# A change to a kernel

A Trainium2 kernel in raw Bass. Each change is traced through the code before it is run; then its result is given, and at the end why.

## The inputs

From the reference program:

~~~python
kernel_name = 'mk_flamingo_gated_d2_seqx_r4_9dbcd0'
~~~

The reference program's inputs, by name, type and shape:

~~~text
x: float32 [8, 512, 256]
ctx_1024: float32 [8, 512, 256]
g_xattn: float32 [2]
g_ffn: float32 [2]
L0_xattn_gamma_media: float32 [256]
L0_xattn_beta_media: float32 [256]
L0_xattn_gamma_lat: float32 [256]
L0_xattn_beta_lat: float32 [256]
L0_xattn_Wq: float32 [256, 1024]
L0_xattn_bq: float32 [1024]
L0_xattn_Wkv: float32 [256, 2048]
L0_xattn_bkv: float32 [2048]
L0_xattn_Wo: float32 [1024, 256]
L0_xattn_bo: float32 [256]
L0_ffn_Wg: float32 [256, 16]
L0_ffn_w1: float32 [16, 256, 1024]
L0_ffn_w2: float32 [16, 1024, 256]
L1_xattn_w_q: float32 [256, 256]
L1_xattn_w_k: float32 [256, 256]
L1_xattn_w_v: float32 [256, 256]
L1_xattn_w_o: float32 [256, 256]
L1_ffn_gate_w: float32 [8, 256]
L1_ffn_gate_bias: float32 [8]
L1_ffn_w1: float32 [8, 512, 256]
L1_ffn_w2: float32 [8, 256, 512]
L1_ffn_w3: float32 [8, 512, 256]
L1_ffn_sw1: float32 [512, 256]
L1_ffn_sw2: float32 [256, 512]
L1_ffn_sw3: float32 [512, 256]
~~~

## The kernel

This version passes the check below. Parts that the changes do not touch are left out, as marked.

~~~python
from contextlib import ExitStack
import numpy as np
import concourse.bass as bass
from concourse import mybir
ALU = mybir.AluOpType
ACT = mybir.ActivationFunctionType
AX = mybir.AxisListType
F32 = mybir.dt.float32
F32R = mybir.dt.float32r
I32 = mybir.dt.int32
P = 128
B, S, D = 8, 512, 256
TB = S // P
NT = B * TB
DC = D // P
BANK = 512
# ... lines 17 to 19 left out
KV0 = 2 * S
KT0 = KV0 // P
def mm3(pe, out, l_hi, l_lo, r_hi, r_lo, start, stop):
    pe.matmul(out, l_hi, r_hi, start=start, stop=False)
    pe.matmul(out, l_hi, r_lo, start=False, stop=False)
    return pe.matmul(out, l_lo, r_hi, start=False, stop=stop)
def known(v, value):
    return isinstance(v, int) and v == value
def flat(ap):
    n = len(ap.shape) - 1
    names = "abcd"[:n]
    return ap.rearrange(f"p {' '.join(names)} -> p ({' '.join(names)})") if n > 1 else ap
# ... lines 32 to 38 stand in the diff
        def sem(name):
            return ctx.enter_context(nc.semaphore("a_" + name))
        w_stage = sb("w_stage", [P, 2, 2, DC, DH0])
        wqk = [sb("wqk_hi", [P, 2, 2, DC, DH0], F32R), sb("wqk_lo", [P, 2, 2, DC, DH0], F32R)]
        wv = [sb("wv_hi", [P, DC, INNER], F32R), sb("wv_lo", [P, DC, INNER], F32R)]
        wo = [sb("wo_hi", [P, H0, D], F32R), sb("wo_lo", [P, H0, D], F32R)]
        cols = sb("cols", [P, 4, DC])
# ... lines 46 to 59 left out
        zero = sb("zero", [P, 1024])
# ... lines 61 to 71 left out
        pj = ctx.enter_context(nc.psum_tensor("a_pj", [P, 2, BANK], F32))
# ... lines 73 to 75 left out
        cleared = sem("cleared")
        w_load = [sem("w_load_A"), sem("w_load_B")]
# ... lines 78 to 82 left out
        set_up = sem("set_up")
# ... lines 84 to 94 left out
        max_done = sem("max_done")
# ... lines 96 to 121 left out
        def at(v4, i):
# ... lines 123 to 156 left out
        def _(sp):
            dma = nc.sync.dma_start
            with nc.allow_non_contiguous_dma(reason="columns of biases, once"):
                for i, a in enumerate((gm, bm, gl, bl)):
                    dma(cols[:, i, :], a.rearrange("(c p) -> p c", p=P)).then_inc(loaded, 16)
                dma(bias[:, :, 0], bq_d.rearrange("(h p) -> p h", p=P)).then_inc(loaded, 16)
                dma(bias[:, :, 1], bkv_d[0:INNER].rearrange("(h p) -> p h", p=P)).then_inc(loaded, 16)
                dma(bias[:, :, 2], bkv_d[INNER:].rearrange("(h p) -> p h", p=P)).then_inc(loaded, 16)
            dma(tbo[:], bo_d.rearrange("(o d) -> o d", o=1).to_broadcast([P, D])).then_inc(loaded, 16)
            dma(tg[:, 0:2], g_x.rearrange("(o d) -> o d", o=1).to_broadcast([P, 2])).then_inc(loaded, 16)
            dma(tg[:, 2:4], g_f.rearrange("(o d) -> o d", o=1).to_broadcast([P, 2])).then_inc(loaded, 16)
            dma(prob[:, 0:2, :], wv_v).then_inc(loaded, 16)
            dma(prob[:, 2:4, :].rearrange("p a (h n) -> p (a h) n", n=D), wo_v).then_inc(loaded, 16)
            def load_tokens(b):
                dma(x_in[:, 0:TB, :], at(cv, b)).then_inc(x_load, 16)
                dma(x_in[:, TB:, :], at(xv, b)).then_inc(x_load, 16)
            def load_w(n, h, par):
                dma(w_stage[:, par, 0], at(wq_v, h)).then_inc(w_load[par], 16)
                dma(w_stage[:, par, 1], at(wk_v, h)).then_inc(w_load[par], 16)
# ... lines 176 to 179 left out
            load_w(2, 2, 0)
            sp.wait_ge(w_split, 2)
            load_w(3, 3, 1)
            sp.wait_ge(set_up, 1)
# ... lines 184 to 189 stand in the diff
                    dma(at(x1v, b - 1), x_acc[:]).then_inc(stored, 16)
                last = known(b, B - 1)
                if not last:
                    sp.wait_ge(acc_init, b + 1)
# ... lines 194 to 200 left out
            batch(0)
            with sp.Fori(1, B - 1) as b:
                batch(b)
            batch(B - 1)
# ... lines 205 to 211 stand in the diff
            for i, value in enumerate((-0.5, EPS, DH0 ** -0.5, 0.0)):
                g.memset(consts[:, i:i + 1], value).then_inc(consts_set, 1)
            def const(i, shape):
                return consts[:, i:i + 1].to_broadcast(shape)
            def split_w(n, par, after):
                pool.wait_ge(w_load[par], after)
# ... lines 218 to 220 left out
                g.tensor_tensor(q, q, const(2, [P, DC * DH0]), ALU.mult).then_inc(w_step, 1)
# ... lines 222 to 225 left out
            def inverse_std(b):
# ... lines 227 to 230 left out
                g.tensor_tensor(vtmp[:], lat, lat, ALU.mult).then_inc(ln_step, 1)
                pool.wait_ge(ln_step, 5 * b + 2)
                g.tensor_tensor(vtmp[:], vtmp[:], flat(mv[:, TB:, 1:2]), ALU.mult).then_inc(ln_step, 1)
# ... lines 234 to 238 left out
                g.tensor_tensor(lat, lat, vtmp[:], ALU.mult).then_inc(rstd_ready, 1)
# ... lines 240 to 255 left out
        def _(act):
            a = nc.scalar.activation
            act.wait_ge(loaded, 16 * N_CONST)
            a(tg[:], tg[:], ACT.Tanh).then_inc(big_hi, 1)
            a(flat(wv[0][:]), flat(prob[:, 0:2, :]), ACT.Copy).then_inc(big_hi, 1)
            a(flat(wo[0][:]), flat(prob[:, 2:4, :]), ACT.Copy).then_inc(big_hi, 1)
            def use_bank(use, u, bank, n, par):
                kind, j = use
                src = pj[:, bank, :]
# ... lines 265 to 269 left out
                if kind == "qk":
                    i = min(j, 1)
                    a(qk_dst(0, j, 1 - par), src, ACT.Identity, bias=qk_bias[:, 1 - par, i:i + 1]).then_inc(hi_done, 1)
                elif kind == "v":
                    a(flat(v[0][:, 2 * j:2 * j + 2, :]), src, ACT.Copy).then_inc(hi_done, 1)
                elif kind == "pro":
                    c, half = j % 2, j // 2
                    a(kvT[0][:, c, half * S:(half + 1) * S], src, ACT.Identity,
                      bias=cols[:, 2 * half + 1, c:c + 1], scale=cols[:, 2 * half, c:c + 1]).then_inc(hi_done, 1)
                else:
                    a(inv_row[:], src, ACT.Copy).then_inc(inv_row_done, 1)
            def prob_high(n, qt):
                for half in range(2):
                    act.wait_ge(t_full, 8 * n + 2 * qt + half + 1)
                    a(pT[0][:, 4 * half:4 * half + 4, qt * P:(qt + 1) * P],
                      ps_t[:, half, :].rearrange("p (k q) -> p k q", k=4), ACT.Copy).then_inc(t_hi, 1)
            def exp(n, qt, par):
                act.wait_ge(max_done, 4 * n + qt + 1)
# ... lines 288 to 329 left out
        def _(dve):
            ve = nc.vector
            def lo(out, ps, hi_ap, bias_ap=None):
                if bias_ap is None:
                    return ve.tensor_tensor(out, ps, hi_ap.bitcast(F32), ALU.subtract)
                return ve.scalar_tensor_tensor(out, ps, bias_ap, hi_ap.bitcast(F32), ALU.add, ALU.subtract)
            def use_bank(use, u, k, bank, n, par, b):
                kind, j = use
                src = pj[:, bank, :]
# ... lines 339 to 342 left out
                if kind == "qk":
                    i = min(j, 1)
                    lo(qk_dst(1, j, 1 - par), src, qk_dst(0, j, 1 - par), qk_bias[:, 1 - par, i:i + 1]).then_inc(pj_out, 1)
                elif kind == "v":
                    lo(flat(v[1][:, 2 * j:2 * j + 2, :]), src, flat(v[0][:, 2 * j:2 * j + 2, :])).then_inc(pj_out, 1)
                elif kind == "pro":
                    c, half = j % 2, j // 2
                    ve.tensor_scalar(src, src, cols[:, 2 * half, c:c + 1],
                                     cols[:, 2 * half + 1, c:c + 1], ALU.mult, ALU.add).then_inc(affine_done, 1)
                    dve.wait_ge(affine_done, 4 * b + j + 1)
                    span = slice(half * S, (half + 1) * S)
                    lo(kvT[1][:, c, span], src, kvT[0][:, c, span]).then_inc(pj_out, 1)
                elif kind == "out":
# ... lines 356 to 358 left out
                    part = flat(x_acc[:, 2 * j:2 * j + 2, :])
                    ve.scalar_tensor_tensor(part, src, tg[:, 0:1], part, ALU.mult, ALU.add).then_inc(pj_out, 1)
                else:
                    dve.wait_ge(inv_row_done, n)
                    dve.wait_ge(pj_full, u + 2)
                    ve.tensor_tensor(o_norm[:], pj[:, 1 - bank, :], inv_row[:], ALU.mult).then_inc(pj_out, 2)
# ... lines 365 to 368 left out
            def prob_low(n, qt):
                for half in range(2):
                    dve.wait_ge(t_hi, 8 * n + 2 * qt + half + 1)
                    dst = pT[1][:, 4 * half:4 * half + 4, qt * P:(qt + 1) * P]
                    src = pT[0][:, 4 * half:4 * half + 4, qt * P:(qt + 1) * P]
                    lo(dst, ps_t[:, half, :].rearrange("p (k q) -> p k q", k=4), src).then_inc(t_out, 1)
# ... lines 375 to 473 left out
        def _(pe):
# ... lines 475 to 493 left out
            def use_bank(use, u, bank, n, par, b, hp, between=None):
                kind, j = use
                dst = pj[:, bank, :]
# ... lines 497 to 508 left out
                elif kind == "v":
                    for kt in (2 * j, 2 * j + 1):
                        for c in range(DC):
                            two = slice(hp * 256, hp * 256 + 256) if isinstance(hp, int) else bass.ds(hp * 256, 256)
# ... lines 513 to 515 left out
                elif kind == "pro":
                    c, half = j % 2, j // 2
# ... lines 518 to 612 left out
def normalise_and_score(nc, name, x_dram, wg_d, E, K, z, logits):
    with ExitStack() as ctx:
        def sb(n, shape, dt=F32):
            return ctx.enter_context(nc.sbuf_tensor(name + n, shape, dt))
        def sem(n):
            return ctx.enter_context(nc.semaphore(name + n))
# ... lines 619 to 630 left out
        def pairs(batch):
# ... lines 632 to 658 left out
        def _(pe):
            t_ = nc.tensor
# ... lines 661 to 683 left out
        def _(dve):
            ve = nc.vector
            def measure(b, i, par):
                dve.wait_ge(x_load[par], 16 * i + 16)
                if b >= 2:
                    dve.wait_ge(z_ready, TB * (b - 1))
                statistics(dve, ve, x[:, b], stats[:, par], mv[:, par], var[:, par], TB, b, bn_done, aggr_done, stats_ready)
# ... lines 691 to 738 left out
def layer0_route(nc, x1_dram, wg_d, K, tg, z, row_i, route_row, route_w):
    with ExitStack() as ctx:
        def sb(name, shape, dt=F32):
            return ctx.enter_context(nc.sbuf_tensor("r_" + name, shape, dt))
        def sem(name):
            return ctx.enter_context(nc.semaphore("r_" + name))
# ... lines 745 to 786 left out
def layer0_experts(nc, z, row_i, d_in, w1_d, w2_d, d_out, K):
    with ExitStack() as ctx:
        def sb(name, shape, dt=F32):
            return ctx.enter_context(nc.sbuf_tensor("e_" + name, shape, dt))
        def sem(name):
            return ctx.enter_context(nc.semaphore("e_" + name))
        def psum(name, banks):
            return ctx.enter_context(nc.psum_tensor("e_" + name, [P, banks, BANK], F32))
# ... lines 795 to 798 left out
        rows = sb("rows", [P, 2, CT0, D])
# ... lines 800 to 823 left out
        def _(sp):
            def load_w1(e, par):
                nc.sync.dma_start(w1_in[:, par], e_at(w1_v, e)).then_inc(w1_load[par], 16)
            def step(e, i, par):
# ... lines 828 to 832 left out
                nc.sync.dma_start(rows[:, par], e_at(in_v, e)).then_inc(row_load[par], 16)
# ... lines 834 to 864 left out
        def _(act):
            a = nc.scalar.activation
            def split_w1(e, i, par):
# ... lines 868 to 870 left out
                a(flat(w1[0][:, par]), flat(w1_in[:, par]), ACT.Copy).then_inc(w1_hi, 1)
            def split_w2(e, i, par):
# ... lines 873 to 875 left out
                a(flat(w2[0][:, par]), flat(w2_in[:, par]), ACT.Copy).then_inc(w2_hi, 1)
            def rows_hi(e, par):
                act.wait_ge(t_full, e + 1)
                a(flat(rT[0][:, par]), ps_t[:, 0, :], ACT.Copy).then_inc(t_hi, 1)
# ... lines 880 to 893 left out
        def _(dve):
# ... lines 895 to 903 left out
            def step(e, i, par):
                for j in range(HB):
                    dve.wait_ge(h_hi, HB * e + j + 1)
                    part = slice(2 * j, 2 * j + 2)
# ... lines 908 to 919 left out
        def _(pe):
            t_ = nc.tensor
# ... lines 922 to 961 left out
H1, DH1 = 16, 16
PAIRS = H1 // 2
KT1 = S // P
VW = 66
AHEAD = 4
STEPS = B * PAIRS
def layer1_attention(nc, x1_dram, ctx_d, wqT_d, wkT_d, wvT_d, woT_d, route_row, route_w, d_out, tg, x3_dram, qk_dram, K):
    with ExitStack() as ctx:
        def sb(name, shape, dt=F32):
            return ctx.enter_context(nc.sbuf_tensor("c_" + name, shape, dt))
        def sem(name):
            return ctx.enter_context(nc.semaphore("c_" + name))
        prob = sb("prob", [P, KT1, 2, S])
# ... lines 975 to 981 stand in the diff
        c_in = sb("c_in", [P, TB, D])
        stats, mv = sb("stats", [P, TB, 6]), sb("mv", [P, TB, 2])
        var, rstd = sb("var", [P, TB]), sb("rstd", [P, TB])
        cT = [sb("cT_hi", [P, DC, S], F32R), sb("cT_lo", [P, DC, S], F32R)]
        yT = [sb("yT_hi", [P, DC, S], F32R), sb("yT_lo", [P, DC, S], F32R)]
# ... lines 987 to 993 stand in the diff
        max_rows = [sb("max_hi", [4, 2, S], F32R), sb("max_lo", [4, 2, S], F32R)]
        pT = [sb("pT_hi", [P, KT1 - 1, 2, S], F32R), sb("pT_lo", [P, KT1 - 1, 2, S], F32R)]
        zero_col = sb("zero_col", [P, 1])
        o_raw = sb("o_raw", [VW, 2, S])
        o_inv, o_parts = sb("o_inv", [P, 2, TB, 2]), sb("o_parts", [P, 2, TB, 2, 2 * DH1])
        o_q = sb("o_q", [P, TB, D])
        oT = [sb("oT_hi", [P, DC, S], F32R), sb("oT_lo", [P, DC, S], F32R)]
        ps_m = ctx.enter_context(nc.psum_tensor("c_max", [P, 2, BANK], F32))
        ps_s = ctx.enter_context(nc.psum_tensor("c_scores", [P, 2, BANK], F32))
        ps_v = ctx.enter_context(nc.psum_tensor("c_values", [P, 2, BANK], F32))
        ps_x = ctx.enter_context(nc.psum_tensor("c_side", [P, 2, BANK], F32))
        w_load, w_hi, w_lo, set_up, cleared = (sem(n) for n in ("w_load", "w_hi", "w_lo", "set_up", "cleared"))
# ... lines 1006 to 1008 left out
        staged = sem("staged")
        rows_set = [sem(f"rows_set{i}") for i in range(4)]
        m_full, max_done = sem("m_full"), sem("max_done")
# ... lines 1012 to 1029 left out
        TURN = {name: j for j, name in enumerate(names)}
        HIGH = {name: j for j, name in enumerate(name for name in names if name[0] in ("ctx", "k", "v", "y", "q", "back", "max"))}
        def side(name):
            return ps_x[:, TURN[name] % 2, :]
        STAGED = {name: j for j, name in enumerate(name for name in names if name[0] in "qk")}
        def v_place(b, kt, part):
            window = v_cols[:, b % 2, kt]
            return bass.AP(tensor=window.tensor, offset=window.offset + DH1 * part, ap=[window.ap[0], [2 * VW, PAIRS], [VW + 2 * DH1, 2], [1, DH1]])
        def per_head(two_tiles, t):
# ... lines 1039 to 1044 stand in the diff
            dma = nc.sync.dma_start
            def load_x(b):
                dma(x[:, b % 4], xv[:, b]).then_inc(x_load, 16)
            def load_ctx(b):
                dma(c_in[:], cv[:, b]).then_inc(c_load, 16)
# ... lines 1050 to 1076 stand in the diff
                for odd in range(2):
                    for part in range(2):
                        at = 64 * odd + 32 + part
                        dma(q_rows[at:at + 1, pairs].bitcast(F32), max_rows[part][2 * odd:2 * odd + 2, g % 2].bitcast(F32)).then_inc(max_set[g % 2], 16)
# ... lines 1081 to 1091 stand in the diff
            keep("k", 1, 0)
            sp.wait_ge(x_full, TURN["ctx", 1, 0] + 1)
# ... lines 1094 to 1101 stand in the diff
            load_ctx(2)
            keep("k", 0, 1)
            keep("k", 1, 1)
            set_max(0)
            for b in range(B):
                more, soon = b + 1 < B, b + 2 < B
                if b:
                    set_rows(3, b)
                    if more:
                        keep("k", 1, b + 1)
                set_max(4 * b + 1)
                if more:
                    keep("q", 0, b + 1)
                    keep("q", 1, b + 1)
# ... lines 1116 to 1137 left out
        def _(pool):
# ... lines 1139 to 1144 left out
            def add_experts(b, t):
# ... lines 1146 to 1149 left out
                g.tensor_tensor(y[:, t], y[:, t], route_w[:, k:k + 1].to_broadcast([P, D]), ALU.mult).then_inc(weighed, 1)
                pool.wait_ge(weighed, k + 1)
                g.tensor_tensor(x[:, b % 4, t], x[:, b % 4, t], y[:, t], ALU.add).then_inc(x2_done, 1)
            def inverse_std(b):
# ... lines 1154 to 1156 left out
                g.tensor_tensor(rstd[:], var[:], K.neg_half[:].to_broadcast([P, TB]), ALU.pow).then_inc(rstd_ready, 1)
                pool.wait_ge(rstd_ready, b + 1)
                g.tensor_tensor(nb[:], flat(mv[:, :, 0:1]), rstd[:], ALU.mult).then_inc(scaled, 1)
                pool.wait_ge(scaled, b + 1)
                g.tensor_tensor(nb[:], zero_col[:].to_broadcast([P, TB]), nb[:], ALU.subtract).then_inc(negated, 1)
            def prob_low(n, kt):
                pool.wait_ge(hi_act, 3 * n + kt)
                g.tensor_tensor(flat(pT[1][:, kt - 1]), flat(prob[:, kt]), flat(pT[0][:, kt - 1]).bitcast(F32), ALU.subtract).then_inc(lo_pool, 1)
# ... lines 1165 to 1171 stand in the diff
            inverse_std(0)
            for t in range(TB):
                fetch(1, t)
            for t in range(TB):
                add_experts(1, t)
            inverse_std(1)
            for n in range(STEPS):
                b, s = n // PAIRS, n % PAIRS
# ... lines 1180 to 1193 left out
        def _(act):
            a = nc.scalar.activation
            def side_high(name, dst):
                act.wait_ge(x_full, TURN[name] + 1)
                a(dst, side(name), ACT.Copy).then_inc(x_hi, 1)
            def turn_high(kind, c, b):
                side_high((kind, c, b), (cT if kind == "ctx" else yT)[0][:, c])
# ... lines 1201 to 1207 stand in the diff
                    act.wait_ge(values_done, 3 * PAIRS * (b - 1))
                act.wait_ge(x_full, TURN["v", i, b] + 1)
                src = side(("v", i, b))
                a(v_place(b, 2 * i, 0), per_head(src, 0), ACT.Copy)
                a(v_place(b, 2 * i + 1, 0), per_head(src, 1), ACT.Copy).then_inc(x_hi, 1)
            def back_high(c, b):
                side_high(("back", c, b), oT[0][:, c])
            def max_high(g):
# ... lines 1216 to 1219 left out
                a(max_rows[0][:, g % 2], side(name)[0:4], ACT.Copy).then_inc(x_hi, 1)
            def normalise(b):
                act.wait_ge(negated, b + 1)
                for t in range(TB):
                    a(y[:, t], x[:, b % 4, t], ACT.Identity, bias=nb[:, t:t + 1], scale=rstd[:, t:t + 1]).then_inc(y_ready, 1)
# ... lines 1225 to 1231 left out
            def prob_high(n, kt):
# ... lines 1233 to 1235 left out
                a(flat(pT[0][:, kt - 1]), flat(prob[:, kt]), ACT.Copy).then_inc(hi_act, 1)
            def copy_sums(f):
                act.wait_ge(values_done, 3 * f + 3)
                if f >= 2:
# ... lines 1240 to 1253 stand in the diff
            turn_high("y", 0, 0)
            turn_high("y", 1, 0)
            project_high("q", 0, 0)
            project_high("q", 1, 0)
            turn_high("ctx", 0, 1)
            turn_high("ctx", 1, 1)
            project_high("k", 0, 1)
            project_high("k", 1, 1)
            max_high(0)
# ... lines 1263 to 1269 stand in the diff
                exp(n, 0)
                if n >= 2:
                    copy_sums(n - 2)
                if s == 5 and soon:
# ... lines 1274 to 1303 left out
        def _(dve):
            ve = nc.vector
            def lo(out, value, hi):
                return ve.tensor_tensor(out, value, hi.bitcast(F32), ALU.subtract)
            def turn_low(kind, c, b):
                name = (kind, c, b)
                dve.wait_ge(x_hi, HIGH[name] + 1)
                both = cT if kind == "ctx" else yT
                lo(both[1][:, c], side(name), both[0][:, c]).then_inc(x_out, 1)
            def project_low(kind, c, b):
                name = (kind, c, b)
                dve.wait_ge(x_hi, HIGH[name] + 1)
                lo(stage[:, 1], side(name), stage[:, 0]).then_inc(x_out, 1)
            def value_low(i, b):
                dve.wait_ge(x_hi, HIGH["v", i, b] + 1)
                src = side(("v", i, b))
                lo(v_place(b, 2 * i, 1), per_head(src, 0), v_place(b, 2 * i, 0))
                lo(v_place(b, 2 * i + 1, 1), per_head(src, 1), v_place(b, 2 * i + 1, 0)).then_inc(x_out, 1)
            def back_low(c, b):
                name = ("back", c, b)
                dve.wait_ge(x_hi, HIGH[name] + 1)
                lo(oT[1][:, c], side(name), oT[0][:, c]).then_inc(x_out, 1)
            def maximum(n, qt):
                g = n // 2
                dve.wait_ge(m_full, TB * n + qt + 1)
# ... lines 1329 to 1335 stand in the diff
                lo(max_rows[1][:, g % 2], side(name)[0:4], max_rows[0][:, g % 2]).then_inc(x_out, 1)
            def finish(i, b):
                f = 8 * b + i
                name = ("fin", i, b)
                src = turned(side(name))
                dve.wait_ge(x_full, TURN[name] + 1)
                ve.reciprocal(o_inv[:, i % 2], src[:, :, 64:66]).then_inc(fin_step, 1)
                dve.wait_ge(fin_step, 2 * f + 1)
                inverse = o_inv[:, i % 2].rearrange("p t (h o) -> p t h o", o=1).to_broadcast([P, TB, 2, 2 * DH1])
                ve.tensor_tensor(o_parts[:, i % 2], src[:, :, 0:64].rearrange("p t (h e) -> p t h e", h=2), inverse, ALU.mult).then_inc(fin_step, 1)
                dve.wait_ge(fin_step, 2 * f + 2)
                parts = o_parts[:, i % 2].rearrange("p t h (s d) -> p t h d s", s=2)
                ve.tensor_reduce(o_q[:, :, 32 * i:32 * i + 32].rearrange("p t (h d) -> p t h d", h=2), parts, AX.X, ALU.add).then_inc(x_out, 1)
            def project_out(i, b):
                name = ("out", i, b)
                dve.wait_ge(x_full, TURN[name] + 1)
                part = flat(x[:, b % 4, 2 * i:2 * i + 2])
                ve.scalar_tensor_tensor(part, side(name), tg[:, 1:2], part, ALU.mult, ALU.add).then_inc(x_out, 1)
            def measure(b):
# ... lines 1355 to 1380 stand in the diff
            turn_low("y", 1, 0)
            project_low("q", 0, 0)
            project_low("q", 1, 0)
# ... lines 1384 to 1393 left out
            measure(1)
# ... lines 1395 to 1441 left out
        def _(pe):
            t_ = nc.tensor
# ... lines 1444 to 1447 left out
            def turn(kind, c, b):
                src = c_in if kind == "ctx" else y
# ... lines 1450 to 1453 left out
                dst = side_bank((kind, c, b))
                for t in range(TB):
                    last = t_.transpose(dst[:, t * P:(t + 1) * P], src[:, t, c * P:(c + 1) * P], K.ident[:])
                last.then_inc(x_full, 1)
            def project(kind, c, b, some=range(DC)):
                both = yT if kind == "q" else cT
                if 0 in some:
                    pe.wait_ge(x_out, TURN["y" if kind == "q" else "ctx", 1, b] + 1)
                    side_bank((kind, c, b))
# ... lines 1463 to 1469 stand in the diff
                if 0 in some:
                    pe.wait_ge(x_out, TURN["ctx", 1, b] + 1)
                    side_bank(("v", i, b))
                dst = side(("v", i, b))
# ... lines 1474 to 1480 stand in the diff
            def turn_maxima(g):
                pe.wait_ge(max_done, 8 * g + 8)
                dst = side_bank(("max", g % 4, g // 4))
                for t in range(TB):
                    last = t_.transpose(dst[0:4, t * P:(t + 1) * P], neg_max[:, g % 2, t], K.ident[:])
                last.then_inc(x_full, 1)
            def turn_sums(i, b):
                pe.wait_ge(o_copied, 8 * b + i + 1)
                dst = turned(side_bank(("fin", i, b)))
                for t in range(TB):
                    last = t_.transpose(dst[:, t], o_raw[:, i % 2, t * P:(t + 1) * P], K.ident[0:VW, 0:VW])
                last.then_inc(x_full, 1)
            def turn_back(c, b):
                pe.wait_ge(x_out, TURN["fin", 4 * c + 3, b] + 1)
                dst = side_bank(("back", c, b))
                for t in range(TB):
                    last = t_.transpose(dst[:, t * P:(t + 1) * P], o_q[:, t, c * P:(c + 1) * P], K.ident[:])
                last.then_inc(x_full, 1)
            def project_out(i, b, some=range(2)):
# ... lines 1500 to 1502 left out
                dst = side(("out", i, b))
                for t in some:
                    rows = slice((2 * i + t) * P, (2 * i + t + 1) * P)
                    for c in range(DC):
                        last = mm3(t_, dst[:, t * D:(t + 1) * D], oT[0][:, c, rows], oT[1][:, c, rows], w_o[0][:, c], w_o[1][:, c],
                                   c == 0, c == DC - 1)
                if 1 in some:
                    last.then_inc(x_full, 1)
            def for_maximum(n, qt):
# ... lines 1512 to 1522 stand in the diff
                if n % 2 == 0 and kt == 0:
                    pe.wait_ge(max_set[g % 2], 64 * (g // 2) + 64)
                if KT1 * n + kt:
                    pe.wait_ge(exp_done, KT1 * n + kt)
                for odd in range(2):
                    rows = slice(64 * odd, 64 * odd + 64)
                    last = t_.matmul(ps_s[:, odd], k_rows[rows, p, kt * P:(kt + 1) * P], q_rows[rows, p], start=True, stop=True)
                last.then_inc(s_full, 1)
            def window(n, kt, odd):
                h = 2 * (n % PAIRS) + odd
                return v_cols[:, n // PAIRS % 2, kt, VW * h:VW * h + VW]
            def first_values(n):
                if n % PAIRS == 0:
                    pe.wait_ge(x_out, TURN["v", 1, n // PAIRS] + 1)
# ... lines 1537 to 1539 left out
                for odd in range(2):
                    last = t_.matmul(ps_v[0:VW, n % 2], window(n, 0, odd).bitcast(F32), prob[:, 0, odd], start=odd == 0, stop=False)
                last.then_inc(first_done, 1)
            def values(n, kt):
                pe.wait_ge(lo_pool, 3 * n + kt)
                for odd in range(2):
                    for part in range(2):
                        last = t_.matmul(ps_v[0:VW, n % 2], window(n, kt, odd), pT[part][:, kt - 1, odd],
                                         start=False, stop=kt == KT1 - 1 and odd == 1 and part == 1)
# ... lines 1549 to 1555 stand in the diff
            project_values(1, 0)
            turn("y", 0, 0)
            turn("y", 1, 0)
            project("q", 0, 0)
# ... lines 1560 to 1568 left out
            for n in range(2, AHEAD):
# ... lines 1570 to 1630 left out
TOP = 2
# ... lines 1632 to 1635 left out
def layer1_gate(nc, x3_dram, wg_d, bias_d, K, tg, z, rows, weight, tile_expert):
    with ExitStack() as ctx:
        def sb(name, shape, dt=F32):
            return ctx.enter_context(nc.sbuf_tensor("g_" + name, shape, dt))
        def sem(name):
            return ctx.enter_context(nc.semaphore("g_" + name))
        J = B * S // R1
        gate_bias = sb("gate_bias", [P, E1])
        logits, rel, ex, scores, biased, first, one, two, both, a, b, picked = (sb(n, [P, NT, E1]) for n in (
# ... lines 1645 to 1660 left out
        def _(sp):
            nc.sync.dma_start(gate_bias[:], bias_d.rearrange("(o d) -> o d", o=1).to_broadcast([P, E1])).then_inc(loaded, 16)
# ... lines 1663 to 1667 left out
        def _(pe):
            pe.wait_ge(chosen_ready, 1)
            nc.tensor.matmul(ps_c[:, 0:NT * E1], K.before[:], flat(both[:]), start=True, stop=True)
            nc.tensor.matmul(ps_n[:, 0:NT * E1], K.ones[:], flat(both[:]), start=True, stop=True).then_inc(counted, 1)
        @block.vector
        def _(dve):
# ... lines 1674 to 1692 left out
            ve.tensor_tensor(both[:], one[:], two[:], ALU.add).then_inc(chosen_ready, 1)
# ... lines 1694 to 1716 left out
def layer1_experts(nc, K, x3_dram, w1_d, w3_d, w2_d, shared, z, rows, tile_expert, tg, rows_in, rows_out):
    with ExitStack() as ctx:
        def sb(name, shape, dt=F32):
            return ctx.enter_context(nc.sbuf_tensor("m_" + name, shape, dt))
        def sem(name):
            return ctx.enter_context(nc.semaphore("m_" + name))
        WN = DC * F1
        w_in = sb("w_in", [P, 3, WN])
        w = [sb("w_hi", [P, 2, 3, WN], F32R), sb("w_lo", [P, 2, 3, WN], F32R)]
# ... lines 1726 to 1736 left out
        w_load, w_hi, w_lo = sem("w_load"), sem("w_hi"), sem("w_lo")
# ... lines 1738 to 1761 left out
        def _(sp):
            dma = nc.sync.dma_start
            def load(j, src):
                dma(w_in[:, j].rearrange("p (c f) -> p c f", c=src.shape[1]), src).then_inc(w2_load if j == 2 else w_load, 16)
            def step(n):
                m = weights_of(n)
                j = n - (B - 1)
                at = slice(j, j + 1) if isinstance(j, int) else bass.ds(j, 1)
# ... lines 1770 to 1780 left out
            def store(n):
                sp.wait_ge(o_out, n + 1)
                if isinstance(n, int) and n < B:
                    dst = xv[:, n]
                else:
                    dst = out_v[:, n - B] if isinstance(n, int) else pick4(out_v, n - B)
# ... lines 1787 to 1867 left out
        def _(dve):
            ve = nc.vector
            def lo(out, value, hi):
                return ve.tensor_tensor(out, value, hi.bitcast(F32), ALU.subtract)
# ... lines 1872 to 1878 left out
            def result(n):
                dve.wait_ge(o_full, n + 1)
                if isinstance(n, int) and n < B:
# ... lines 1882 to 1884 left out
                    ve.scalar_tensor_tensor(flat(res[:]), flat(ps_o[:]), tg[:, 3:4], flat(x[:]), ALU.mult, ALU.add).then_inc(o_out, 1)
# ... lines 1886 to 1888 left out
            def step(n, par):
                for f in range(FT1):
# ... lines 1891 to 1893 left out
                    ve.tensor_tensor(hT[0][:, par, f], act_h[:, f % 2], ps_h[:, f % 2, 1], ALU.mult).then_inc(g_ready, 1)
                    if not known(n, 0) or f >= 2:
                        dve.wait_ge(h_out, FT1 * n + f - 1)
                    ve.tensor_tensor(g[:, f % 2], act_h[:, f % 2], ps_h[:, f % 2, 1], ALU.mult).then_inc(g_ready, 1)
# ... lines 1898 to 1915 left out
        def _(pe):
            t_ = nc.tensor
            def first_products(n, par, slot):
                m = weights_of(n)
                pe.wait_ge(w_lo, 2 * m + 2)
# ... lines 1921 to 1941 left out
            def turn_rows(n):
                if isinstance(n, int) and n < B:
                    src = z[:, TB * n:TB * n + TB]
                else:
                    src = row_in
# ... lines 1947 to 1968 left out
def layer1_gather(nc, x3_dram, rows, weight, rows_out, out_dram):
    with ExitStack() as ctx:
        def sb(name, shape, dt=F32):
            return ctx.enter_context(nc.sbuf_tensor("f_" + name, shape, dt))
        def sem(name):
            return ctx.enter_context(nc.semaphore("f_" + name))
        acc = sb("acc", [P, NT, D])
        parts = sb("parts", [P, NT, TOP, D])
# ... lines 1977 to 1990 left out
        def _(pool):
            def wait(b):
                pool.wait_ge(fetched[b % 2], 16 * TB * TOP * (b // 2 + 1))
            for t in range(NT):
                if t % TB == 0 and t >= 2 * TB:
                    wait(t // TB - 2)
                for c in range(TOP):
                    nc.gpsimd.indirect_dma_start(parts[:, t, c, :], None, rows_out, bass.IndirectOffsetOnAxis(ap=rows[:, c, t:t + 1], axis=0)).then_inc(fetched[t // TB % 2], 16)
# ... lines 1999 to 2001 left out
        def _(dve):
            dve.wait_ge(x_load, 16 * B)
            for t in range(NT):
                if t % TB == 0:
                    dve.wait_ge(fetched[t // TB % 2], 16 * TB * TOP * (t // TB // 2 + 1))
                for c in range(TOP):
                    if c:
                        dve.wait_ge(added, TOP * t + c)
                    nc.vector.scalar_tensor_tensor(acc[:, t, :], parts[:, t, c, :], weight[:, c, t:t + 1], acc[:, t, :],
                                                   ALU.mult, ALU.add).then_inc(added, 1)
class Constants:
    def __init__(self, nc, ctx):
        def sb(name, shape, dt=F32):
            return ctx.enter_context(nc.sbuf_tensor("k_" + name, shape, dt))
        self.ident = sb("ident", [P, P])
        self.ident_r = sb("ident_r", [P, P], F32R)
        self.ones = sb("ones", [P, P])
        self.before = sb("before", [P, P])
# ... lines 2020 to 2023 left out
    def fill(self, nc, ctx):
        step = ctx.enter_context(nc.semaphore("k_step"))
        with nc.Block() as block:
            @block.gpsimd
            def _(pool):
                g = nc.gpsimd
                g.memset(self.ident[:], 0.0).then_inc(step, 1)
                g.memset(self.ones[:], 1.0).then_inc(step, 1)
# ... lines 2032 to 2035 left out
                g.affine_select(out=self.ident[:], in_=self.ident[:], compare_op=ALU.not_equal, fill=1.0, base=0,
# ... lines 2037 to 2041 left out
                g.tensor_copy(self.ident_r[:], self.ident[:]).then_inc(step, 1)
                pool.wait_ge(step, 9)
def flamingo(nc, t_in, out):
    with ExitStack() as ctx:
        def dram(name, shape):
            return nc.dram_tensor(name, shape, F32).ap()
        K = Constants(nc, ctx)
        tg = ctx.enter_context(nc.sbuf_tensor("tg", [P, 4], F32))
# ... lines 2050 to 2061 stand in the diff
            with ExitStack() as normalised:
                z = normalised.enter_context(nc.sbuf_tensor("z0", [P, NT, D], F32))
                row_i = normalised.enter_context(nc.sbuf_tensor("row_i", [P, NT], I32))
                layer0_route(nc, x1, t_in["L0_ffn_Wg"], K, tg, z, row_i, route_row, route_w)
                layer0_experts(nc, z, row_i, rows0_in, t_in["L0_ffn_w1"], t_in["L0_ffn_w2"], rows0_out, K)
            layer1_attention(nc, x1, t_in["ctx_1024"], t_in["L1_xattn_w_q"], t_in["L1_xattn_w_k"], t_in["L1_xattn_w_v"],
                             t_in["L1_xattn_w_o"], route_row, route_w, rows0_out, tg, x3, qk, K)
        rows = ctx.enter_context(nc.sbuf_tensor("rows", [P, TOP, NT], I32))
        weight = ctx.enter_context(nc.sbuf_tensor("weight", [P, TOP, NT], F32))
        tile_expert = ctx.enter_context(nc.sbuf_tensor("tile_expert", [P, NR], I32))
        with ExitStack() as normalised:
            z = normalised.enter_context(nc.sbuf_tensor("z", [P, NT, D], F32))
            layer1_gate(nc, x3, t_in["L1_ffn_gate_w"], t_in["L1_ffn_gate_bias"], K, tg, z, rows, weight, tile_expert)
            layer1_experts(nc, K, x3, t_in["L1_ffn_w1"], t_in["L1_ffn_w3"], t_in["L1_ffn_w2"],
                           (t_in["L1_ffn_sw1"], t_in["L1_ffn_sw3"], t_in["L1_ffn_sw2"]), z, rows, tile_expert, tg, rows1_in, rows1_out)
        layer1_gather(nc, x3, rows, weight, rows1_out, out)
def kernel(**inputs):
# ... lines 2079 to 2086 left out
    t_in = {k: nc.dram_tensor(k + "_in", v.shape, mybir.dt.from_np(v.dtype), kind="ExternalInput").ap() for k, v in arrays.items()}
# ... lines 2088 to 2091 left out
~~~

## The check

Each version is built for the chip and then run in the instruction-level simulator with its race detector on. The run must end, and the outputs must be finite and agree with the reference within bounds. A version can fail by a data race, a semaphore race, a deadlock, NaN or inf, wrong values, a read of memory that it has not written, or a refusal by the build. The simulator fills memory that was never written with NaN and refuses most reads of bytes that still belong to an earlier tile. The race detector takes semaphore waits and drains, with what follows from them, as order. Queue order serves between TensorE's matmuls and transposes, except in the row-tile case below; on another engine it does not order a compute instruction's write after an earlier compute instruction's read, whatever the distance. It also counts as data races, when nothing orders them, two engines on one PSUM bank and 32-partition quadrant, reads included; two matmuls from different row tiles of one tiling mode into one bank and quadrant; and two Pool instructions in which different Q7 cores both read or both write the same 16 partitions, the cores being counted from each operand's start partition. A wait on an engine's compute instruction covers its earlier compute instructions. Most reads of SBUF or PSUM bytes last written under another tensor's name are refused, padding included.

## Change 1, to the kernel above

~~~diff
--- before.py
+++ after.py
@@ -32,7 +32,8 @@
 def pick(ap, i):
     one = ap[:, i:i + 1] if isinstance(i, int) else ap[:, bass.ds(i, 1)]
     return one.rearrange("p o n -> p (o n)")
-def layer0_attention(nc, t_in, ident, tg, x1_dram, tables):
+def layer0_attention(nc, t_in, K, tg, x1_dram, tables, qk_dram):
+    ident = K.ident
     with ExitStack() as ctx:
         def sb(name, shape, dt=F32):
             return ctx.enter_context(nc.sbuf_tensor("a_" + name, shape, dt))
@@ -184,6 +185,13 @@
             for table in tables:
                 wide = table.rearrange("(p k r) d -> p k (r d)", p=P, r=1024 // D)
                 dma(wide, zero[:].rearrange("p (o n) -> p o n", o=1).to_broadcast([P, wide.shape[1], 1024])).then_inc(cleared, 16)
+            for par in range(2):
+                for c in range(DC):
+                    for empty in (32, 96):
+                        q_none = qk_dram[par, 0, c, empty:empty + 16].rearrange("r (j k) n -> r j (k n)", k=2)
+                        dma(q_none, zero[0:16].rearrange("p (o n) -> p o n", o=1).to_broadcast([16, 2, 1024])).then_inc(cleared, 16)
+                        k_ones = qk_dram[par, 1, c, empty:empty + 16].rearrange("r j (k n) -> r (j k) n", n=P)
+                        dma(k_ones, K.ones[0:16].rearrange("p (o n) -> p o n", o=1).to_broadcast([16, 16, P])).then_inc(cleared, 16)
             def batch(b):
                 if not known(b, 0):
                     sp.wait_ge(pj_out, pj_start(b, 0) + 11)
@@ -205,7 +213,7 @@
             sp.wait_ge(pj_out, pj_start(B - 1, 3) + 17)
             dma(x1v[:, B - 1], x_acc[:]).then_inc(stored, 16)
             sp.wait_ge(stored, 16 * B)
-            sp.wait_ge(cleared, 16 * len(tables))
+            sp.wait_ge(cleared, 16 * len(tables) + 256)
         @block.gpsimd
         def _(pool):
             g = nc.gpsimd
@@ -975,7 +983,8 @@
         spare = prob[:].rearrange("p k o n -> p (k o) n")
         w_in = spare[:, 0:3].rearrange("p a (c n) -> p a c n", c=DC)
         wo_in = spare[:, 3].rearrange("p (c n) -> p c n", c=DC)
-        w_qkv = [sb("w_hi", [P, 3, DC, D], F32R), sb("w_lo", [P, 3, DC, D], F32R)]
+        w_qk = [sb("wqk_hi", [P, 2, DC, D], F32R), sb("wqk_lo", [P, 2, DC, D], F32R)]
+        w_v = [sb("wv_hi", [P, DC, D], F32R), sb("wv_lo", [P, DC, D], F32R)]
         w_o = [sb("wo_hi", [P, DC, D], F32R), sb("wo_lo", [P, DC, D], F32R)]
         x = sb("x", [P, 4, TB, D])
         y = sb("y", [P, TB, D])
@@ -987,7 +996,6 @@
         stage = sb("stage", [P, 2, S], F32R)
         q_rows = sb("q_rows", [P, PAIRS, S], F32R)
         k_rows = sb("k_rows", [P, PAIRS, S], F32R)
-        none = sb("none", [2, S])
         v_cols = sb("v_cols", [P, 2, KT1, PAIRS * 2 * VW], F32R)
         neg_max = sb("neg_max", [P, 2, TB, 4])
         nb = sb("nb", [P, TB])
@@ -1039,6 +1047,12 @@
             return two_tiles[:, t * D:(t + 1) * D].rearrange("p (j b d) -> p j b d", b=2, d=DH1)
         def turned(ap):
             return ap.rearrange("p (t c) -> p t c", c=P)[:, :, 0:VW]
+        def by_row(kind, odd):
+            return w_in[:, kind].rearrange("p c (h j o d) -> p (c h) o d j", h=2, o=2, d=DH1)[:, :, odd]
+        def by_column(w, kind, odd):
+            return w[:, kind].rearrange("p c (h o d j) -> p (c h) o d j", h=2, o=2, d=DH1)[:, :, odd]
+        def max_bank(n, qt):
+            return ps_v if n < AHEAD and qt % 2 else ps_m
         block = ctx.enter_context(nc.Block())
         @block.sync
         def _(sp):
@@ -1050,27 +1064,20 @@
             def keep(kind, c, b):
                 sp.wait_ge(x_out, TURN[kind, c, b] + 1)
                 if b >= 2:
-                    sp.wait_ge(rows_set[2 * c], 224 * (b - 1))
-                    sp.wait_ge(rows_set[2 * c + 1], 224 * (b - 1))
-                dst = qk_dram[b % 2, kind == "k", c].rearrange("a p n -> p a n")
-                dma(dst, stage[:].bitcast(F32)).then_inc(staged, 16)
+                    sp.wait_ge(rows_set[2 * c], 32 * (b - 1))
+                    sp.wait_ge(rows_set[2 * c + 1], 32 * (b - 1))
+                rows = qk_dram[b % 2, kind == "k", c].rearrange("(o s d) j n -> o (d j) s n", o=2, s=4)
+                for odd in range(2):
+                    half = stage[64 * odd:64 * odd + 64].bitcast(F32)
+                    dma(rows[odd][:, 0:4:3] if kind == "k" else rows[odd][:, 0:2], half).then_inc(staged, 16)
+                    dma(rows[odd][:, 1] if kind == "k" else rows[odd][:, 3], half[:, 0]).then_inc(staged, 16)
             def set_rows(quarter, b):
-                c, at_dim = quarter // 2, 64 * (quarter % 2)
-                pairs = slice(2 * quarter, 2 * quarter + 2)
+                c, pairs = quarter // 2, slice(2 * (quarter % 2), 2 * (quarter % 2) + 2)
                 if b:
                     sp.wait_ge(s_full, KT1 * (PAIRS * (b - 1) + 2 * quarter + 2))
-                else:
-                    sp.wait_ge(cleared, 3)
-                sp.wait_ge(staged, 16 * (max(STAGED["q", c, b], STAGED["k", c, b]) + 1))
-                for odd in range(2):
-                    at = 64 * odd
-                    for kind, parts in ((0, (0, 1, None, 0)), (1, (0, 0, None, 1))):
-                        dst = (k_rows if kind else q_rows)[:, pairs].bitcast(F32)
-                        for slot, part in enumerate(parts):
-                            if part is not None:
-                                src = qk_dram[b % 2, kind, c, part, at_dim:at_dim + 64].rearrange("(j o d) n -> o d j n", o=2, d=DH1)[odd]
-                                dma(dst[at + 16 * slot:at + 16 * slot + 16], src).then_inc(rows_set[quarter], 16)
-                    dma(q_rows[at + 32:at + 34, pairs].bitcast(F32), none[:].rearrange("p (o n) -> p o n", o=1).to_broadcast([2, 2, S])).then_inc(rows_set[quarter], 16)
+                sp.wait_ge(staged, 64 * (max(STAGED["q", c, b], STAGED["k", c, b]) + 1))
+                for kind, rows in enumerate((q_rows, k_rows)):
+                    dma(rows[:, 2 * quarter:2 * quarter + 2].bitcast(F32), qk_dram[b % 2, kind, c][:, pairs]).then_inc(rows_set[quarter], 16)
             def set_max(g):
                 sp.wait_ge(x_out, TURN["max", g % 4, g // 4] + 1)
                 pairs = slice(2 * (g % 4), 2 * (g % 4) + 2)
@@ -1081,11 +1088,11 @@
             def store(b):
                 sp.wait_ge(x_out, TURN["out", 1, b] + 1)
                 dma(x3v[:, b], x[:, b % 4]).then_inc(stored, 16)
+            load_x(0)
             load_ctx(0)
             for i, w in enumerate((wqT_d, wkT_d, wvT_d)):
                 dma(w_in[:, i], w.rearrange("(c p) n -> p c n", p=P)).then_inc(w_load, 16)
             dma(wo_in, woT_d.rearrange("(c p) n -> p c n", p=P)).then_inc(w_load, 16)
-            load_x(0)
             load_x(1)
             load_x(2)
             keep("k", 0, 0)
@@ -1094,8 +1101,8 @@
             load_ctx(1)
             keep("q", 0, 0)
             set_rows(0, 0)
+            keep("q", 1, 0)
             set_rows(1, 0)
-            keep("q", 1, 0)
             set_rows(2, 0)
             set_rows(3, 0)
             sp.wait_ge(x_full, TURN["ctx", 1, 1] + 1)
@@ -1165,7 +1172,6 @@
             for t in range(TB):
                 fetch(0, t)
             g.memset(zero_col[:], 0.0).then_inc(zeroed, 1)
-            g.memset(q_rows[:].bitcast(F32), 0.0).then_inc(cleared, 1)
             pool.wait_ge(zeroed, 1)
             for t in range(TB):
                 add_experts(0, t)
@@ -1201,7 +1207,7 @@
             def project_high(kind, c, b):
                 name = (kind, c, b)
                 if STAGED[name]:
-                    act.wait_ge(staged, 16 * STAGED[name])
+                    act.wait_ge(staged, 64 * STAGED[name])
                 side_high(name, stage[:, 0])
             def value_high(i, b):
                 if b >= 2:
@@ -1240,14 +1246,16 @@
                     act.wait_ge(x_full, TURN["fin", (f - 2) % PAIRS, (f - 2) // PAIRS] + 1)
                 a(o_raw[:, f % 2], ps_v[0:VW, f % 2, :], ACT.Copy).then_inc(o_copied, 1)
             act.wait_ge(w_load, 64)
-            act.wait_ge(set_up, 1)
-            a(flat(w_qkv[0][:]), flat(w_in), ACT.Copy).then_inc(w_hi, 1)
+            for kind in range(2):
+                for odd in range(2):
+                    a(by_column(w_qk[0], kind, odd), by_row(kind, odd), ACT.Copy, scale=DH1 ** -0.5 if kind else 1.0).then_inc(w_hi, 1)
+            a(flat(w_v[0][:]), flat(w_in[:, 2]), ACT.Copy).then_inc(w_hi, 1)
             a(flat(w_o[0][:]), flat(wo_in), ACT.Copy).then_inc(w_hi, 1)
             turn_high("ctx", 0, 0)
             turn_high("ctx", 1, 0)
             project_high("k", 0, 0)
             project_high("k", 1, 0)
-            act.wait_ge(cleared, 3)
+            act.wait_ge(cleared, 1)
             value_high(0, 0)
             value_high(1, 0)
             normalise(0)
@@ -1263,7 +1271,7 @@
             normalise(1)
             turn_high("y", 0, 1)
             turn_high("y", 1, 1)
-            act.wait_ge(w_lo, 2)
+            act.wait_ge(w_lo, 6)
             for n in range(STEPS):
                 b, s = n // PAIRS, n % PAIRS
                 more, soon = b + 1 < B, b + 2 < B
@@ -1329,7 +1337,7 @@
                 if n % 2 == 0 and qt == 0 and g >= 2:
                     dve.wait_ge(x_full, TURN["max", (g - 2) % 4, (g - 2) // 4] + 1)
                 two = neg_max[:, g % 2, qt].rearrange("p (o j) -> p o j", j=2)[:, :, n % 2]
-                ve.tensor_reduce(two, ps_m[:], AX.X, ALU.max, negate=True).then_inc(max_done, 1)
+                ve.tensor_reduce(two, max_bank(n, qt)[:], AX.X, ALU.max, negate=True).then_inc(max_done, 1)
             def max_low(g):
                 name = ("max", g % 4, g // 4)
                 dve.wait_ge(x_hi, HIGH[name] + 1)
@@ -1355,26 +1363,28 @@
                 dve.wait_ge(x2_done, TB * b + TB)
                 statistics(dve, ve, x[:, b % 4], stats, mv, var, TB, b, bn_done, aggr_done, stats_ready)
             ones = v_cols[:].bitcast(F32).rearrange("p a k (j w) -> p (a k j) w", w=2 * VW)
-            dve.wait_ge(w_load, 64)
-            ve.tensor_scalar(flat(w_in[:, 1]), flat(w_in[:, 1]), DH1 ** -0.5, None, ALU.mult).then_inc(set_up, 1)
             ve.memset(v_cols[:].bitcast(F32), 0.0).then_inc(set_up, 1)
-            for at in (32, 96):
-                ve.memset(k_rows[at:at + 16].bitcast(F32), 0.0).then_inc(set_up, 1)
-            ve.memset(none[:], 0.0).then_inc(set_up, 1)
-            dve.wait_ge(set_up, 5)
+            dve.wait_ge(set_up, 1)
             ve.memset(ones[:, :, 64:65], 1.0)
             ve.memset(ones[:, :, 2 * VW - 1:2 * VW], 1.0).then_inc(cleared, 1)
-            ve.memset(k_rows[32:34].bitcast(F32), 1.0)
-            ve.memset(k_rows[96:98].bitcast(F32), 1.0).then_inc(cleared, 1)
-            dve.wait_ge(w_hi, 1)
-            lo(flat(w_qkv[1][:]), flat(w_in), flat(w_qkv[0][:])).then_inc(w_lo, 1)
-            dve.wait_ge(w_hi, 2)
+            for kind in range(2):
+                for odd in range(2):
+                    dve.wait_ge(w_hi, 2 * kind + odd + 1)
+                    high, low = by_column(w_qk[0], kind, odd), by_column(w_qk[1], kind, odd)
+                    if kind:
+                        scaled_row = by_row(kind, odd)
+                        ve.tensor_scalar(scaled_row, scaled_row, DH1 ** -0.5, None, ALU.mult).then_inc(set_up, 1)
+                        dve.wait_ge(set_up, odd + 2)
+                    lo(low, by_row(kind, odd), high).then_inc(w_lo, 1)
+            dve.wait_ge(w_hi, 5)
+            lo(flat(w_v[1][:]), flat(w_in[:, 2]), flat(w_v[0][:])).then_inc(w_lo, 1)
+            dve.wait_ge(w_hi, 6)
             lo(flat(w_o[1][:]), flat(wo_in), flat(w_o[0][:])).then_inc(w_lo, 1)
             turn_low("ctx", 0, 0)
             turn_low("ctx", 1, 0)
+            measure(0)
             project_low("k", 0, 0)
             project_low("k", 1, 0)
-            measure(0)
             value_low(0, 0)
             value_low(1, 0)
             turn_low("y", 0, 0)
@@ -1463,7 +1473,7 @@
                 dst = side((kind, c, b))
                 w, cols = "qk".index(kind), slice(c * P, (c + 1) * P)
                 for i in some:
-                    last = mm3(t_, dst, w_qkv[0][:, w, i, cols], w_qkv[1][:, w, i, cols], both[0][:, i], both[1][:, i], i == 0, i == DC - 1)
+                    last = mm3(t_, dst, w_qk[0][:, w, i, cols], w_qk[1][:, w, i, cols], both[0][:, i], both[1][:, i], i == 0, i == DC - 1)
                 if DC - 1 in some:
                     last.then_inc(x_full, 1)
             def project_values(i, b, some=range(2)):
@@ -1474,7 +1484,7 @@
                 for t in some:
                     rows = slice((2 * i + t) * P, (2 * i + t + 1) * P)
                     for c in range(DC):
-                        last = mm3(t_, dst[:, t * D:(t + 1) * D], cT[0][:, c, rows], cT[1][:, c, rows], w_qkv[0][:, 2, c], w_qkv[1][:, 2, c],
+                        last = mm3(t_, dst[:, t * D:(t + 1) * D], cT[0][:, c, rows], cT[1][:, c, rows], w_v[0][:, c], w_v[1][:, c],
                                    c == 0, c == DC - 1)
                 if 1 in some:
                     last.then_inc(x_full, 1)
@@ -1512,11 +1522,12 @@
                 p = n % PAIRS
                 if p % 2 == 0 and qt == 0:
                     pe.wait_ge(rows_set[p // 2], 224 * (n // PAIRS + 1))
-                if TB * n + qt:
-                    pe.wait_ge(max_done, TB * n + qt)
+                behind = TB * n + qt - (n < AHEAD)
+                if behind > 0:
+                    pe.wait_ge(max_done, behind)
                 for odd in range(2):
                     rows = slice(64 * odd, 64 * odd + 64)
-                    last = t_.matmul(ps_m[:, odd], q_rows[rows, p, qt * P:(qt + 1) * P], k_rows[rows, p], start=True, stop=True)
+                    last = t_.matmul(max_bank(n, qt)[:, odd], q_rows[rows, p, qt * P:(qt + 1) * P], k_rows[rows, p], start=True, stop=True)
                 last.then_inc(m_full, 1)
             def scores(n, kt):
                 p, g = n % PAIRS, n // 2
@@ -1549,7 +1560,7 @@
                 last.then_inc(values_done, 1)
             turn("ctx", 0, 0)
             turn("ctx", 1, 0)
-            pe.wait_ge(w_lo, 2)
+            pe.wait_ge(w_lo, 5)
             project("k", 0, 0)
             project("k", 1, 0)
             project_values(0, 0)
@@ -2050,12 +2061,12 @@
         x1, x3 = dram("x1_dram", (B, S, D)), dram("x3_dram", (B, S, D))
         rows0_in, rows0_out = dram("rows0_in_dram", (E0 * C0, D)), dram("rows0_out_dram", (E0 * C0, D))
         rows1_in, rows1_out = dram("rows1_in_dram", (NR * R1, D)), dram("rows1_out_dram", (NR * R1, D))
-        qk = dram("qk_dram", (2, 2, DC, 2, P, S))
+        qk = dram("qk_dram", (2, 2, DC, P, 4, S))
         K.fill(nc, ctx)
         layer0_attention(nc, tuple(t_in[n] for n in (
             "x", "ctx_1024", "g_xattn", "g_ffn", "L0_xattn_gamma_media", "L0_xattn_beta_media", "L0_xattn_gamma_lat",
             "L0_xattn_beta_lat", "L0_xattn_Wq", "L0_xattn_bq", "L0_xattn_Wkv", "L0_xattn_bkv", "L0_xattn_Wo", "L0_xattn_bo")),
-            K.ident, tg, x1, (rows0_in, rows1_in))
+            K, tg, x1, (rows0_in, rows1_in), qk)
         with ExitStack() as routed:
             route_row = routed.enter_context(nc.sbuf_tensor("route_row", [P, NT], I32))
             route_w = routed.enter_context(nc.sbuf_tensor("route_w", [P, NT], F32))
~~~

### Trace

1. The diff in order.
- `layer0_attention` takes `K` and `qk_dram`, with `ident = K.ident`.
- Layer 0 SP queue: 16 new fills of `qk_dram` from `zero` and `K.ones`, each incrementing `cleared`. The closing wait becomes `16 * len(tables) + 256`.
- `w_qkv` splits into `w_qk` and `w_v`; `none` goes.
- Helpers `by_row`, `by_column` and `max_bank` are added.
- `keep` makes four DMAs, and `rows_set` is awaited there at 32 per batch.
- `set_rows` makes two DMAs, and `staged` counts 64 per keep.
- `load_x(0)` and `keep("q", 1, 0)` move earlier.
- The Pool memset of `q_rows` goes.
- ACT and DVE weight splits become six `w_hi` and six `w_lo` steps; `cleared` is awaited at 1.
- The maxima alternate between `ps_m` and `ps_v` for n < 4, with the wait `behind`.
- The PE uses the new weight names and waits for `w_lo` 5.
- `qk` becomes `(2, 2, DC, P, 4, S)`.

2. Layer 0 fills: does the count match? The loops give 2 `par` x 2 `c` x 2 `empty` x 2 DMAs = 16 DMAs, at 16 each 256. The wait adds exactly 256. For shapes, `qk_dram[par, 0, c, 32:48]` is [16, 4, 512]; `"r (j k) n -> r j (k n)"` with k=2 is [16, 2, 1024], equal to the broadcast of `zero[0:16]`. The ones view is [16, 16, 128], equal to the broadcast of `K.ones[0:16]`. `K.fill` runs before this function, so `ones` is written. Both sides agree.

3. `keep`: do the rows land where `set_rows` reads them? `"(o s d) j n -> o (d j) s n"` with o=2, s=4 leaves d=16, j=4, so `rows[odd]` is [64, 4, 512]. For q, `0:2` takes high and low, and slot 3 takes high. For k, slots 0 and 3 (`0:4:3`) take high and low, and slot 1 takes high. The removed tuples were `(0, 1, None, 0)` and `(0, 0, None, 1)`: the same placement. Slot 2 covers partitions 32..47 and 96..111, which are the `empty` fills. Every byte of a quarter is therefore written before `set_rows` reads it.

4. The projection order: does a stage partition equal 64*odd + 4*d + j? `by_column` names columns `(h o d j)`, with h=2, o=2, d=16, and so j=4; `project` takes `slice(c * P, (c + 1) * P)`, so h equals c. `by_row` reads the original `(h j o d)`. Pair 4c+j is then quarter 2c + j//2, with local pairs `2 * (quarter % 2)` onward, as the new `set_rows` takes them. The permutation is consistent.

5. Weight split counts. ACT increments `w_hi` four times, then 5 for `w_v` and 6 for `w_o`. DVE waits 1, 2, 3, 4, 5, 6. The scaling of k in place happens after the corresponding `w_hi` wait, so ACT has already read that part; `set_up` is 1 after the memset, then 2 and 3, matching `odd + 2`. The high part is scaled by 0.25, which is exact, so high and low belong to the same value. `w_lo` reaches 4, 5, 6; the PE's 5 covers k, q and v, and the later ACT wait for 6 is met.

6. `staged`: four DMAs at 16 give 64 per keep. `64 * STAGED[name]` and `64 * (max(...) + 1)` match that. The order now is `keep("q", 0, 0)`, `set_rows(0, 0)`, `keep("q", 1, 0)`; quarter 0 needs only c=0, so the move does not starve it.

7. `rows_set`: do all waits follow the new count? The old `set_rows` made, for each `odd`, three q parts, three k parts and one `none` copy: 7, times 2 = 14 DMAs, 14 x 16 = 224. The new one makes two:
`for kind, rows in enumerate((q_rows, k_rows)):` with `.then_inc(rows_set[quarter], 16)`, so 32 per batch. `keep` was altered to `32 * (b - 1)`. In `for_maximum` the line stands as context, unchanged:
`pe.wait_ge(rows_set[p // 2], 224 * (n // PAIRS + 1))`.
For n=0, qt=0, the PE waits for `rows_set[0]` >= 224, while `set_rows(0, 0)` brings it to 32.

8. Could later batches bring it to 224? That needs seven calls for quarter 0. For b=1, `set_rows` first executes `sp.wait_ge(s_full, KT1 * (PAIRS * (b - 1) + 2 * quarter + 2))`, which for quarter 0 is 4 x 2 = 8. `s_full` is incremented only by `scores` on the PE. `scores(0, 0)` itself waits `max_set[0]` >= 64, which comes from `set_max(0)`; that waits on `x_out` of the maxima, which `max_low(0)` raises only after `turn_maxima(0)`; that in turn waits for `max_done` 8, and those need `for_maximum(0, 0)`. Whatever the omitted PE order, the first maximum cannot start and nothing else can raise the semaphore. Even the full run, 8 x 32 = 256, reaches 224 only at batch 6 and never 448.

9. The remaining place, `max_bank`: n=0 gives `behind` -1, 0, 1, 2 for qt 0..3; qt=2 waits until qt=0 has been reduced before reusing `ps_m`, and qt=3 likewise for `ps_v`. At n=3, qt=3 the value is 14; at n=4, qt=0 it is 16, since the subtraction stops. Whether `first_values(0)` meets an unread maximum in `ps_v` depends on omitted PE lines, but that comes after the blocked wait.

10. Weighing. Layer 0, the weight split and the staging close by count and shape, and no printed access before the first maximum is left unordered. The stale 224 on the PE is certain on every schedule: `rows_set[0]` stops at 32, SP stands at its own wait, and all later engines stand behind. The forecast is a hang in layer 1 attention at the first maximum.

Verdict before the run: it deadlocks (chance of passing: 2 in 100).

### Result

The version deadlocked.

~~~text
DeadlockException: Deadlock detected!
simulate(): machine quiescent with 56 timeline(s) still parked — deadlock:
  core 0 I-10535: parked on SemWait { wait: SyncWait { sync_type: semaphore, id: 188, ant_name: Some("c_x_full"), wait_mode: sem_ge_imm, wait_value: Some(15), wait_reg: None }, receive_overhead_ns: 8 }
  core 0 I-12477: parked on SemWait { wait: SyncWait { sync_type: semaphore, id: 196, ant_name: Some("c_m_full"), wait_mode: sem_ge_imm, wait_value: Some(1), wait_reg: None }, receive_overhead_ns: 7 }
[cut]
~~~

## Trying a fix

Step 7 found this fault. The message shows `c_m_full` parked at 1, the reduction waiting for the first maximum that the PE never issues behind `rows_set` at 224; `c_x_full` at 15 is another engine waiting for a later side product. The count must be 32 per batch.

~~~diff
--- before.py
+++ after.py
@@ -1522,5 +1522,5 @@
                 p = n % PAIRS
                 if p % 2 == 0 and qt == 0:
-                    pe.wait_ge(rows_set[p // 2], 224 * (n // PAIRS + 1))
+                    pe.wait_ge(rows_set[p // 2], 32 * (n // PAIRS + 1))
                 behind = TB * n + qt - (n < AHEAD)
                 if behind > 0:
~~~

Two DMAs of 16 give each quarter 32 per batch, so the PE's wait now matches both `set_rows` and `keep`. No semaphore, tile or space is added. What remains is whatever the hang hid: the early maxima in `ps_v` against `first_values`, whose left-out lines may need a wait on `max_done`, and the rewritten staging layout. Its printed counts close, so a pass is likely. Chance of passing: 80 in 100.

The patched version passed the check.

The run confirms the patch: with 32 per batch, the PE starts each quarter's maxima after both of that batch's row loads, and the check passes. It was not run on a chip. The patch cures the fault and gives up no overlap and no part of the change. `keep` already counted 32, so no other printed wait on `rows_set` needs mending. The first try's "another engine" for `c_x_full` rests on left-out lines; ACT's `max_high(0)` is the likely place.

## Why change 1 failed

A wait for at least a count passes only if increments that do not themselves depend on that wait can deliver the count. It must ask for no more than that, and for enough to cover the work it is meant to follow. This follows from the semaphore's own arithmetic. Before the change, 224 was exactly what one call of `set_rows` delivered, so the PE's first maxima were both released and ordered after the loads. The patched count again equals one full delivery per batch. A chip would hang too (not run): the Trainium skill's page on debugging hangs names unsatisfiable semaphore waits as a usual cause.

The trace in hindsight. The forecast of a deadlock was right. Steps 7 and 8 decided it, and both hold. Step 9 left open whether `first_values(0)` could meet an unread maximum in `ps_v`, and said that omitted PE lines decide it. The patched version keeps `max_bank` and passed, so the simulator found no fault there; the ordering lines remain unprinted. The new layout of `qk_dram`, the `staged` counts and the weight split passed in the same run, as steps 2 to 6 had reckoned.

To carry over. When a change alters how many times a round increments a semaphore, or by how much, recount the increments per round and check every wait on that semaphore, including those on other engines that appear in the diff only as context.
